# Relational graph layer followed by edge-masked multi-head attention and feed-forward

A Trainium2 kernel in raw Bass, and a series of changes to it. Each change is traced through the code, then its result is given.

The kernel runs 625 nodes as five tiles of 128 rows. TensorE counts edges per relation into PSUM windows, and ScalarE stores the counts as adjT with one s_adj increment per window. Ring units (z, m, cnt, wt, h2T, q, k, v) rotate through banks 5 to 7: TensorE fills a bank and increments s_unit, ScalarE and VectorE take out high and low parts, and VectorE frees the bank through s_ufree. Between units, gemm steps accumulate relation and bias terms into banks 0 to 4, and the attention steps then run scores, transposes and value matmuls per head. GpSimd fills constants and computes low parts, the Sync queue moves rows and weights, and explicit semaphores order everything.

## The inputs

The reference program's inputs, by name, type and shape:

~~~text
x: float32 [625, 512]
src: int32 [10000]
dst: int32 [10000]
edge_type_3: int32 [10000]
node_type_3: int32 [625]
L0_gnn_W_rel: float32 [3, 512, 512]
L0_gnn_b_rel: float32 [3, 512]
L0_gnn_W_self: float32 [3, 512, 512]
L0_gnn_b_self: float32 [3, 512]
L1_gnn_W_qkv: float32 [1536, 512]
L1_gnn_b_qkv: float32 [1536]
L1_gnn_W_ff: float32 [512, 512]
L1_gnn_b_ff: float32 [512]
~~~

## The kernel

This version passes the check below. Parts that the changes do not touch are left out, as marked.

~~~python
from contextlib import ExitStack
import concourse.bass as bass
from concourse import mybir
F32 = mybir.dt.float32
F32R = mybir.dt.float32r
F16 = mybir.dt.float16
F8 = mybir.dt.float8e4
U32 = mybir.dt.uint32
I32 = mybir.dt.int32
ALU = mybir.AluOpType
ACT = mybir.ActivationFunctionType
AX = mybir.AxisListType
P = 128
BIG = 1.0e30
EPS = 1e-5
EXACT16 = 2048
def gnn_kernel(nc, x_d, src_d, dst_d, etype_d, ntype_d, wrel_d, brel_d, wself_d, bself_d,
               wqkv_d, bqkv_d, wff_d, bff_d, out_d):
    N, D = x_d.shape
    E = src_d.shape[0]
    R = wrel_d.shape[0]
    T = wself_d.shape[0]
    DK = 64
    H = D // DK
    KD = D // P
    NT = -(-N // P)
    NP = NT * P
    LAST = N - (NT - 1) * P
    EVEN = LAST // 16 * 16
    EL = 125
    EC = E // EL
    WIN = 32
    NW = NP // WIN
    G, F = 6, 1
    PIPE_FROM, PIPE_OVER = 8, 11
    HALF = NP // 2
    NK = N + N % 2
    KEY_COLS = (HALF, NK - HALF)
    SORTED = NT + T - 1
    SP = SORTED * P
    KEYS = NT * R * WIN
    SCALE = float(DK) ** -0.5
    BG = 32
    BROWS = 2 * BG + R + T
    NS, NPR = 3, 6
    assert (N, D, E, R, T) == (625, 512, 10000, 3, 3) and EC * EL == E
    with ExitStack() as ctx:
        def sb(name, shape, dt):
            return ctx.enter_context(nc.sbuf_tensor(name, shape, dt))
        def sem(name):
            return ctx.enter_context(nc.semaphore(name))
# ... lines 52 to 89 left out
        Z_BYTES = 2 * KD * NP * 4
        W_BYTES = 2 * KD * D * 4
        RAW_BYTES = KD * D * 4
        ctx.enter_context(nc.sbuf_tensor("arena", [P, 167936 // 4], F32))
        arena0 = nc.sbuf_base - 167936
        def place(name, offset, shape, dt):
            return nc.alloc_sbuf_tensor_at(name, shape, dt, offset=arena0 + offset)
# ... lines 97 to 151 left out
        sorted_d = nc.dram_tensor("sorted_rows", [SP, D], F32, kind="Internal").ap()
        self_d = nc.dram_tensor("self_rows", [SP, D], F32, kind="Internal").ap()
        norm_hl = place("norm_hl", o_r4 + 35328, [P, 2, H, DK], F32R)
        banks = ctx.enter_context(nc.psum_tensor("banks", [P, 8, 512], F32))
# ... lines 156 to 229 left out
        def z_units(r):
            return [("z", r, dt, half) for dt in range(KD) for half in range(2)]
        schedule = z_units(0) + z_units(1)
        for it in range(NT):
            schedule += [("gemm", 0, it), ("m", it, 0), ("m", it, 1)]
        schedule += [("cnt", 0, 0), ("cnt", 1, 0)] + z_units(2)
        wt_units = [("wt", g, kt) for g in range(3) for kt in range(KD)]
        for it in range(NT):
            schedule += [("gemm", 1, it)] + wt_units[(0, 3, 6, 8, 10)[it]:(3, 6, 8, 10, 12)[it]]
        schedule += [("wt", 3, 0), ("wt", 3, 1)]
        for it in range(NT):
            schedule += [("gemm", 2, it), ("sum", it)]
            if it >= 2:
                schedule.append(("h2T", it - 2, 0))
            schedule.append(("ln", it))
# ... lines 245 to 250 left out
        number = {u: n for n, u in enumerate(ring)}
        def bank(u):
            return banks[:, 5 + number[u] % 3, :]
        pipe_side = {w: [] for w in range(NW)}
# ... lines 255 to 259 left out
        def pipe_bank(u):
            return banks[:, 2 + pipe_no[u] % 3, :]
        act_units = [u for u in ring if u[0] in ("z", "wt", "h2T", "q", "k")]
        act_done = {u: n + 1 for n, u in enumerate(act_units)}
        m_units = [u for u in ring if u[0] == "m"]
        def m_cols(part):
            return (0, 4 * P) if part == 0 else (4 * P, P)
        TURN, PV, RB, FF, FF_STEP = 3.2, 2.8, 10.8, 2.2, 0.3
# ... lines 268 to 288 left out
        KCOPY = [(a, hh) for a in range(KD) for hh in range(2)]
        KCOPY_DVE = [(a, 1) for a in range(KD - 2, KD)]
        KCOPY_POOL = [c for c in KCOPY if c not in KCOPY_DVE]
        def pv_place(it, a):
            return banks[:, 4, a * P:(a + 1) * P] if it < NT - 1 else banks[:, a, 0:P]
        def split_count(n):
            return 4 * min(n, KD) + 2 * max(n - KD, 0)
        WINDOW_CHUNKS, PICK, PICKED, BOUNDS, EDGE_KEYS, MASKS, BIASES = 3, 6, 7, 10, 11, 14, 16
        BIASES_IN = 9 * 16
        FILLS = 25
        RSUMS, SSUMS = NT * (R - 1), R * (NT - 1)
        b_raw = ybuf[0:BROWS, 0, :]
        block = ctx.enter_context(nc.Block())
        @block.sync
        def _(sp):
            sp.dma_start(edges_i[:, 1, :], dst_d.rearrange("(c p) -> c p", p=EL)).then_inc(s_dst, 16)
# ... lines 305 to 308 left out
            sp.dma_start(xs[0:EVEN, NT - 1, :], x_d[(NT - 1) * P:(NT - 1) * P + EVEN, :]).then_inc(s_x, 16)
            sp.dma_start(xs[EVEN:LAST, NT - 1, :], x_d[(NT - 1) * P + EVEN:N, :]).then_inc(s_x, 16)
            sp.wait_ge(s_x, 48)
            def self_weights(t):
                sp.dma_start(w_self[:, t * KD * D:(t + 1) * KD * D].rearrange("p (k n) -> p k n", k=KD),
                             wself_d[t].rearrange("(k p) n -> p k n", p=P)).then_inc(s_wself[t], 16)
            self_weights(0)
            sp.wait_ge(s_scat, 16 * NT)
            for half, (t0, t1) in enumerate(((0, 2), (2, SORTED))):
                sp.dma_start(hs[:, t0:t1, :], sorted_d[t0 * P:t1 * P, :].rearrange("(t p) d -> p t d", p=P)
                             ).then_inc(s_hs[half], 16)
            self_weights(1)
            self_weights(2)
            for q in range(R + 4):
# ... lines 323 to 328 left out
                elif q >= 2:
                    sp.wait_ge(s_unit, number[("wt", q - 2 - R, KD - 1)] + 1)
                if q < R:
                    w = wrel_d[q].rearrange("(k p) n -> p k n", p=P)
# ... lines 333 to 337 left out
            for it in range(NT):
                rows = P if it < NT - 1 else EVEN
                sp.wait_ge(s_fin, it + 1)
                sp.dma_start(out_d[it * P:it * P + rows, :], ybuf[0:rows, it % 2, :]).then_inc(s_out[it % 2], 16)
            it = NT - 1
            sp.dma_start(out_d[it * P + EVEN:N, :], ybuf[EVEN:LAST, it % 2, :]).then_inc(s_out[it % 2], 16)
            sp.wait_ge(s_out[0], 16 * (-(-NT // 2) + 1))
            sp.wait_ge(s_out[1], 16 * (NT // 2))
        @block.gpsimd
        def _(pool):
            nc.gpsimd.memset(ntype_i[:], 0).then_inc(s_fill, 1)
            nc.gpsimd.memset(xs[:, NT - 1, :], 0.0).then_inc(s_fill, 1)
            nc.gpsimd.memset(ident[:], 0.0).then_inc(s_fill, 1)
            pool.wait_ge(s_fill, 3)
            nc.gpsimd.affine_select(out=ident[:], in_=ident[:], compare_op=ALU.not_equal, fill=1.0, base=0,
# ... lines 353 to 365 left out
            pool.wait_ge(s_fill, 4)
            nc.gpsimd.tensor_copy(ident16[:], ident[:]).then_inc(s_fill, 1)
            nc.gpsimd.tensor_copy(ident_r[:], ident[:]).then_inc(s_ident, 1)
            nc.gpsimd.memset(zero_rows[:], 0.0).then_inc(s_fill, 1)
            nc.gpsimd.memset(ones[:], 1.0).then_inc(s_fill, 1)
# ... lines 371 to 376 left out
            nc.gpsimd.memset(full[:, 0:1], -1.0).then_inc(s_fill, 1)
            nc.gpsimd.affine_select(out=below[:], in_=ones[:], compare_op=ALU.is_gt, fill=0.0, base=0,
                                    pattern=[[1, P]], channel_multiplier=-1).then_inc(s_fill, 1)
            nc.gpsimd.memset(sel6[:], 0.0).then_inc(s_fill, 1)
            nc.gpsimd.memset(mask6[:], 0.0).then_inc(s_fill, 1)
            nc.gpsimd.memset(eps_c[:], EPS).then_inc(s_fill, 1)
            pool.wait_ge(s_fill, 20)
            for r in range(R):
                nc.gpsimd.memset(sel6[:, r, r:BROWS:BG], 1.0).then_inc(s_fill, 1)
            def weights_lo(q, kt):
                pool.wait_ge(s_whi, q + 1)
                nc.gpsimd.tensor_tensor(w_hl[q % 2][:, 1, kt], raw[q % 2][:, kt],
                                        w_hl[q % 2][:, 0, kt].bitcast(F32), ALU.subtract).then_inc(s_wlo, 1)
            pool.wait_ge(s_place, 1)
            pool.wait_ge(s_zero, 16)
# ... lines 392 to 408 left out
            for n, u in enumerate(m_units):
                _, it, part = u
                c0, cn = m_cols(part)
                pool.wait_ge(s_ln, n + 1)
                pool.wait_ge(s_ufree, number[u] + 1)
                nc.gpsimd.tensor_tensor(mask_add[:, it, c0:c0 + cn], mask_add[:, it, c0:c0 + cn],
                                        mlog[:, n % 2, 0:cn], ALU.subtract).then_inc(s_mask, 1)
            for kt in range(KD):
                weights_lo(2, kt)
            for it in range(NT):
                pool.wait_ge(s_bias, BIASES_IN)
                pool.wait_ge(s_y, it + 1)
                nc.gpsimd.tensor_tensor(xs[:, it, :], xs[:, it, :], bff_rows[:], ALU.add).then_inc(s_xb, 1)
            pool.wait_ge(s_xb, NT)
            for n, (a, hh) in enumerate(KCOPY_POOL):
# ... lines 424 to 427 left out
                nc.gpsimd.tensor_copy(k_lo[other:other + 64, 2 * a + hh, 0:NK],
                                      k_lo[me:me + 64, 2 * a + hh, 0:NK].bitcast(F32)).then_inc(s_kcl, 1)
            pool.wait_ge(s_kcl, len(KCOPY_POOL))
            for n in range(NT * KD):
                it, a = divmod(n, KD)
# ... lines 433 to 436 left out
        def _(act):
# ... lines 438 to 448 left out
            def weights_hi(q):
                act.wait_ge(s_raw[q % 2], 16 * (q // 2 + 1))
                if q < 2:
                    act.wait_ge(s_pipe, len(pipe))
                else:
                    act.wait_ge(s_gemm, q - 1)
                nc.scalar.activation(w_hl[q % 2][:, 0], raw[q % 2][:], ACT.Copy).then_inc(s_whi, 1)
            def standard_deviation(layer, t0, t1, count):
                act.wait_ge(s_var, count)
                nc.scalar.activation(rstd[:, layer, t0:t1, 0], mv[:, layer, t0:t1, 1], ACT.Sqrt,
                                     bias=eps_c[:]).then_inc(s_std, 1)
            def store_window(w):
                act.wait_ge(s_slot, G * (w + 1))
                nc.scalar.activation(adjT[:, :, :, w * WIN:(w + 1) * WIN],
                                     banks[:, w % 2, 0:NT * R * WIN].rearrange("p (t r i) -> p t r i", t=NT, r=R),
                                     ACT.Copy).then_inc(s_adj, 1)
            act.wait_ge(s_fill, FILLS)
            nc.scalar.activation(warm[:, 0:1], eps_c[:], ACT.Sqrt)
            act.wait_ge(s_x, 48)
# ... lines 468 to 472 left out
            def rows0(it):
                nc.scalar.activation(in0[:, it, :], xs[:, it, :], ACT.Relu, bias=shift[:, 0, it:it + 1],
                                     scale=rstd[:, 0, it, 1:2]).then_inc(s_y0, 1)
            def h16_hi(it):
                act.wait_ge(s_y0, it + 1)
                nc.scalar.activation(h16[:, 0, it, :], in0[:, it, :], ACT.Copy).then_inc(s_h16hi, 1)
            for it in range(NT):
                rows0(it)
            act.dma_start(bv_rows[:], bqkv_d[2 * D:3 * D].partition_broadcast(P)).then_inc(s_bias, 16)
            act.dma_start(bff_rows[:], bff_d.partition_broadcast(P)).then_inc(s_bias, 16)
            def unit_part(u):
                kind = u[0]
                if kind not in ("z", "wt", "h2T", "q", "k"):
                    return
                act.wait_ge(s_unit, number[u] + 1)
                if kind == "h2T":
                    it = u[1]
                    ins = nc.scalar.activation(h2T[:, 0, :, it * P:(it + 1) * P],
                                               bank(u).rearrange("p (k i) -> p k i", k=KD), ACT.Relu)
                elif kind == "z":
                    _, r, dt, half = u
                    if u == ("z", 0, 0, 0):
                        act.wait_ge(s_h16lo, NT)
                    if u == ("z", 1, 0, 0):
                        act.wait_ge(s_kept, 16 * SORTED)
                    ins = nc.scalar.activation(zT[r % 2][:, 0, dt, half * HALF:(half + 1) * HALF],
                                               bank(u)[:, 0:HALF], ACT.Copy)
                elif kind == "wt":
                    _, g, kt = u
                    if u == ("wt", 0, 0):
                        act.wait_ge(s_mask, len(m_units))
                    to = wqkvT[:, 0, kt, g * D:(g + 1) * D] if g < 3 else wffT[:, 0, kt, :]
                    ins = nc.scalar.activation(to, bank(u), ACT.Copy)
                else:
                    _, a, half = u
                    n = a if kind == "k" else KD + a
                    cn = KEY_COLS[half] if kind == "k" else HALF
                    if n == 0:
                        act.wait_ge(s_keys, BIASES)
                    if n >= 2:
                        act.wait_ge(s_qk, split_count(n - 1))
                    ins = nc.scalar.activation(qk_f[:, n % 2, half * HALF:half * HALF + cn], bank(u)[:, 0:cn],
                                               ACT.Identity, bias=bqk[:, n:n + 1],
                                               scale=-SCALE if kind == "q" else 1.0)
                ins.then_inc(s_uhi, 1)
            def pipe_copy(u):
                kind, t = u
                act.wait_ge(s_pipe, pipe_no[u] + 1)
                if kind == "turn":
                    to = hsT[:, t % 4]
                    if t >= 4:
                        act.wait_ge(s_pipe, pipe_no[("self", t - 4)] + 1)
                    ins = nc.scalar.activation(to, pipe_bank(u).rearrange("p (k i) -> p k i", k=KD), ACT.Copy)
                else:
                    ins = nc.scalar.activation(hs[:, t, :], pipe_bank(u), ACT.Copy)
                ins.then_inc(s_pcopy, 1)
            for w in range(NW):
# ... lines 530 to 533 left out
                if w == 4:
                    act.wait_ge(s_bias, BIASES_IN)
                    nc.scalar.activation(bhl[:], b_raw, ACT.Copy).then_inc(s_bhi, 1)
                if 9 <= w < 9 + NT:
                    h16_hi(w - 9)
            weights_hi(0)
            n_ln = 0
            for u in schedule:
# ... lines 542 to 552 left out
                if u[0] == "ln":
# ... lines 554 to 556 left out
                    if it >= 2:
                        act.wait_ge(s_unit, number[("h2T", it - 2, 0)] + 1)
                    nc.scalar.activation(ybuf[:, it % 2, :], xs[:, it, :], ACT.Identity, bias=shift[:, 1, it:it + 1],
                                         scale=rstd[:, 1, it, 1:2]).then_inc(s_y, 1)
# ... lines 561 to 574 left out
                if u[0] == "q" and u[2] == 1:
                    a = u[1]
                    act.wait_ge(s_uhi, act_done[u])
                    for hh in range(2):
                        me = 64 * hh
                        nc.scalar.activation(q_st[me:me + 64, 2 * a + hh, :], qk_f[me:me + 64, (KD + a) % 2, :],
                                             ACT.Copy).then_inc(s_qhi, 1)
            for step in attention:
                kind, n = step
# ... lines 584 to 611 left out
        def _(dve):
            links = [0]
            def chain(ins):
                links[0] += 1
                ins.then_inc(s_chain, 1)
                dve.wait_ge(s_chain, links[0])
# ... lines 618 to 628 left out
            def statistics(layer, it):
                chain(nc.vector.bn_stats(stats[:, it, :], xs[:, it, :]))
                return nc.vector.bn_aggr(mv[:, layer, it, :], stats[:, it, :])
# ... lines 632 to 657 left out
            def window_bounds():
                dve.wait_ge(s_prep, 4)
                brow = banks[0:1, 3, 0:2 * NW]
                chain(nc.vector.tensor_copy(bounds_f[:, 0:2, 0:NW], brow.rearrange("p (b w) -> p b w", b=2)))
                chain(nc.vector.scalar_tensor_tensor(out=bounds_f[:, 2, 0:NW], in0=bounds_f[:, 0, 0:NW], scalar=1.0,
                                                     in1=bounds_f[:, 1, 0:NW], op0=ALU.add, op1=ALU.max))
                chain(nc.vector.tensor_tensor(bounds_f[:, 3, 0:NW], bounds_f[:, 2, 0:NW], bounds_f[:, 0, 0:NW],
                                              ALU.subtract))
                chain(nc.vector.tensor_reduce(bounds_f[:, 3, NW:NW + 1], bounds_f[:, 3, 0:NW], AX.X, ALU.max))
                nc.vector.tensor_copy(bounds[:, 2, 0:NW + 1], bounds_f[:, 3, 0:NW + 1]).then_inc(s_keys, 1)
                nc.vector.tensor_copy(bounds[:, 0, 0:NW], bounds_f[:, 0, 0:NW]).then_inc(s_keys, 1)
                nc.vector.tensor_copy(bounds[:, 1, 0:NW], bounds_f[:, 2, 0:NW]).then_inc(s_keys, 1)
            def chunk_keys():
                nc.vector.tensor_copy(edge_keys[0:EL, :, 0:EC], banks[0:EL, 2, 192:192 + 2 * EC]
                                      .rearrange("p (k c) -> p k c", k=2)).then_inc(s_keys, 1)
            def node_types():
                dve.wait_ge(s_nodes, 32)
                nc.vector.tensor_copy(ntype_f[:], ntype_i[:]).then_inc(s_type, 1)
            def type_masks():
                dve.wait_ge(s_prep, 5)
                for t in range(T):
                    nc.vector.tensor_scalar(type_mask[:, :, t], banks[:, 4, 400:400 + NT], float(t), None,
                                            ALU.is_equal).then_inc(s_type, 1)
# ... lines 681 to 693 left out
            def tile_types():
                chain(nc.vector.tensor_scalar(tile_off[:, 0, :], tile_iota[0:1, :], type_base[0:1, 1:2], None,
                                              ALU.is_ge))
                chain(nc.vector.scalar_tensor_tensor(out=tile_off[:, 1, :], in0=tile_iota[0:1, :],
                                                     scalar=type_base[0:1, 2:3], in1=tile_off[:, 0, :],
                                                     op0=ALU.is_ge, op1=ALU.add))
                nc.vector.tensor_scalar(tile_off_i[:], tile_off[:, 1, :], float(KD * D), None, ALU.mult
                                        ).then_inc(s_place, 1)
            def masks():
                dve.wait_ge(s_fill, FILLS)
                dve.wait_ge(s_type, 1 + T)
                for g in range(3):
                    nc.vector.tensor_copy(mask6[:, :, g * BG + R:g * BG + R + T], type_mask[:]
                                          ).then_inc(s_keys, 1)
            def biases():
                dve.wait_ge(s_prep, 7)
                nc.vector.tensor_copy(bqk[:, 0:KD], banks[:, 5, KD:2 * KD]).then_inc(s_keys, 1)
                nc.vector.tensor_scalar(bqk[:, KD:2 * KD], banks[:, 5, 0:KD], -SCALE, None, ALU.mult
                                        ).then_inc(s_keys, 1)
            def factors(layer, t0, t1):
                chain(nc.vector.reciprocal(rstd[:, layer, t0:t1, 1], rstd[:, layer, t0:t1, 0]))
                nc.vector.scalar_tensor_tensor(out=shift[:, layer, t0:t1], in0=mv[:, layer, t0:t1, 0], scalar=-1.0,
                                               in1=rstd[:, layer, t0:t1, 1], op0=ALU.mult, op1=ALU.mult
                                               ).then_inc(s_factor, 1)
            def one_hots(to_row, to_key, row, key, w):
                nc.vector.tensor_scalar(to_row, iota[:, 0:P], -1.0, row, ALU.add, ALU.is_equal)
                return key_one_hot(to_key, key, w)
            def key_one_hot(to_key, key, w):
                return nc.vector.tensor_scalar(to_key, iota[:], float(KEYS * w), key, ALU.add, ALU.is_equal)
            def hot_group(w):
                par = w % 2
                if w >= 2:
                    dve.wait_ge(s_slot, G * (w - 1))
                nc.vector.tensor_tensor(row_hot[:, par], iota[:, 0:P].unsqueeze(1).broadcast_to([P, G, P]),
                                        picked_row[:, w * G:(w + 1) * G].unsqueeze(2).broadcast_to([P, G, P]),
                                        ALU.is_equal)
                for k in range(G):
                    n = w * G + k
                    key_one_hot(key_hot[:, par, k, :], picked[:, 1, n:n + 1], w).then_inc(s_hot, 1)
            def all_groups():
                with dve.If(widest > G):
                    dve.wait_ge(s_adj, NW)
                    for w in range(NW):
                        lo = dve.value_load(bounds[0:1, 0, w:w + 1], min_val=0, max_val=EC)
# ... lines 738 to 746 left out
                        counts = banks[:, w % 2, 0:KEYS].rearrange("p (t r i) -> p t r i", t=NT, r=R)
                        nc.vector.tensor_copy(adjT[:, :, :, w * WIN:(w + 1) * WIN], counts).then_inc(s_copied, 1)
                        dve.wait_ge(s_copied, w + 1)
                        nc.vector.tensor_tensor(
                            adjT_res[:, :, :, w * WIN:(w + 1) * WIN], counts, adjT[:, :, :, w * WIN:(w + 1) * WIN],
                            ALU.subtract, saturate=False).then_inc(s_stored, 1)
                nc.vector.engine_nop().then_inc(s_whole, 1)
            def unit_part(u):
                kind = u[0]
                b = bank(u)
                dve.wait_ge(s_unit, number[u] + 1)
                if u in act_done:
                    dve.wait_ge(s_uhi, act_done[u])
                if kind == "h2T":
                    it = u[1]
                    nc.vector.scalar_tensor_tensor(
                        out=h2T[:, 1, :, it * P:(it + 1) * P], in0=b.rearrange("p (k i) -> p k i", k=KD), scalar=0.0,
                        in1=h2T[:, 0, :, it * P:(it + 1) * P].bitcast(F32), op0=ALU.max, op1=ALU.subtract
                    ).then_inc(s_ufree, 1)
                elif kind == "cnt":
                    half = u[1]
                    cols = slice(half * HALF, (half + 1) * HALF)
                    lo_rows = slice(2 * BG, BROWS)
                    chain(nc.vector.tensor_copy(cnt6[:, cols], b[0:BROWS, 0:HALF]))
                    nc.vector.tensor_tensor(cnt6[lo_rows, cols], b[lo_rows, 0:HALF],
                                            cnt6[lo_rows, cols].bitcast(F32), ALU.subtract).then_inc(s_ufree, 1)
                elif kind == "z":
                    _, r, dt, half = u
                    cols = slice(half * HALF, (half + 1) * HALF)
                    nc.vector.tensor_tensor(zT[r % 2][:, 1, dt, cols], b[:, 0:HALF],
                                            zT[r % 2][:, 0, dt, cols].bitcast(F32), ALU.subtract
                                            ).then_inc(s_ufree, 1)
                elif kind == "wt":
                    _, g, kt = u
                    to = (lambda part: wqkvT[:, part, kt, g * D:(g + 1) * D]) if g < 3 else \
                         (lambda part: wffT[:, part, kt, :])
                    nc.vector.tensor_tensor(to(1), b, to(0).bitcast(F32), ALU.subtract).then_inc(s_ufree, 1)
                elif kind == "m":
                    _, it, part = u
# ... lines 786 to 791 left out
                    nc.vector.tensor_scalar(mask_add[:, it, c0:c0 + cn], b[:, 0:cn], 0.0, BIG,
                                            ALU.is_equal, ALU.mult).then_inc(s_ufree, 1)
                elif kind == "v":
                    jt = u[1]
                    dve.wait_ge(s_bias, BIASES_IN)
                    nc.vector.tensor_tensor(v_sb[:, jt, :], b, bv_rows[:], ALU.add).then_inc(s_ufree, 1)
                elif kind == "q":
                    nc.vector.engine_nop().then_inc(s_ufree, 1)
                    if u[2] == 1 and u[1] < KD - 1:
                        split_q(u[1])
                else:
                    nc.vector.engine_nop().then_inc(s_ufree, 1)
                    if u[2] == 1:
                        split_k(u[1])
            def split_q(a):
                f = qk_f[:, (KD + a) % 2, :]
                for hh in range(2):
                    me, other = 64 * hh, 64 - 64 * hh
                    dve.wait_ge(s_qhi, 2 * a + hh + 1)
                    nc.vector.tensor_tensor(q_st[other:other + 64, 2 * a + hh, :], f[me:me + 64],
                                            q_st[me:me + 64, 2 * a + hh, :].bitcast(F32), ALU.subtract
                                            ).then_inc(s_qk, 1)
            def split_k(a):
                f = qk_f[:, a % 2, 0:NK]
                for hh in range(2):
                    me = 64 * hh
                    nc.vector.tensor_copy(k_hi[me:me + 64, 2 * a + hh, 0:NK], f[me:me + 64]).then_inc(s_qk, 1)
                for hh in range(2):
                    me = 64 * hh
# ... lines 821 to 824 left out
                    if (a, hh) in KCOPY_DVE:
                        other = 64 - 64 * hh
                        dve.wait_ge(s_qk, 4 * a + hh + 3)
                        nc.vector.tensor_copy(k_lo[other:other + 64, 2 * a + hh, 0:NK],
                                              k_lo[me:me + 64, 2 * a + hh, 0:NK].bitcast(F32)).then_inc(s_kcd, 1)
            dve.wait_ge(s_keys, PICKED)
            dve.wait_ge(s_fill, 11)
# ... lines 832 to 841 left out
            ins.then_inc(s_var, 1)
            dve.wait_ge(s_fill, FILLS)
            sorted_places()
            dve.wait_ge(s_std, 1)
# ... lines 846 to 867 left out
            def relation_sum(n):
                jt, step = divmod(n, R - 1)
                if step:
                    dve.wait_ge(s_rsum, n)
                nc.vector.tensor_tensor(rel_sum[:, jt, :], adjT[:, jt, 0, :] if step == 0 else rel_sum[:, jt, :],
                                        adjT[:, jt, step + 1, :], ALU.add).then_inc(s_rsum, 1)
            def source_sum(n):
                r, step = divmod(n, NT - 1)
                if step:
                    dve.wait_ge(s_ssum, n)
                nc.vector.tensor_tensor(src_sum[:, r, :], adjT[:, 0, r, :] if step == 0 else src_sum[:, r, :],
                                        adjT[:, step + 1, r, :], ALU.add).then_inc(s_ssum, 1)
# ... lines 880 to 963 left out
        def _(pe):
            mm = nc.tensor.matmul
            PASSES = ((0, 0), (0, 1), (1, 0))
# ... lines 967 to 973 left out
            mm(banks[0:EC, 3, 64:64 + NW], win_c[:, 2:3].broadcast_to([NW, EC]), ident[0:NW, 0:NW], start=True,
               stop=True, skip_group_check=True).then_inc(s_prep, 1)
            pe.wait_ge(s_keys, PICK)
            for k in range(2):
# ... lines 978 to 988 left out
            pe.wait_ge(s_keys, PICKED)
            nc.tensor.transpose(banks[:, 4, 400:400 + NT], ntype_f[:], ident[0:NT, 0:NT]).then_inc(s_prep, 1)
            pe.sem_inc(s_taken, F)
            filled = pe.alloc_register(name="filled_pe")
            pe.reg_mov(filled, F)
            def first_chunks(w):
                if w >= 2:
                    pe.wait_ge(s_adj, w - 1)
                for k in range(G):
                    pe.wait_ge(s_hot, w * G + k + 1)
                    mm(banks[:, w % 2, 0:KEYS], row_hot[:, w % 2, k, :], key_hot[:, w % 2, k, :],
                       start=(k == 0), stop=True, skip_group_check=True).then_inc(s_slot, 1)
            first_chunks(0)
            pe.wait_ge(s_type, 1 + T)
            pe.wait_ge(s_fill, FILLS)
            for b in (5, 6, 7):
                mm(banks[:, b, NK - HALF:HALF], ident16[:], ident16[:, 0:NP - NK], start=True, stop=True)
            mm(banks[:, 4, 420:420 + NT * T], below[:], type_mask[:].rearrange("p n t -> p (n t)"), start=True,
               stop=True, skip_group_check=True)
            for it in range(NT):
                ins = mm(banks[:, 4, 420 + (it + 1) * T:420 + (NT + 1) * T].rearrange("p (n t) -> p n t", t=T), ones[:],
                         type_mask[:, it:it + 1, :].broadcast_to([P, NT - it, T]),
                         start=False, stop=True, skip_group_check=True)
            ins.then_inc(s_prep, 1)
            def all_chunks():
                with pe.If(widest > G):
                    pe.wait_ge(s_adj, NW)
                    for w in range(NW):
                        count = pe.value_load(bounds[0:1, 2, w:w + 1], min_val=1, max_val=EC)
# ... lines 1018 to 1021 left out
                        with pe.Fori(0, count, F):
                            pe.wait_ge(s_further, pe.snap(filled, min_val=1, max_val=1 << 20))
                            pe.reg_add(filled, filled, F)
                            for k in range(F):
                                mm(banks[:, w % 2, 0:KEYS], further_row[:, k, :], further_key[:, k, :],
                                   start=False, stop=True, skip_group_check=True).then_inc(s_taken, 1)
                        mm(banks[:, w % 2, 500:501], ident16[:], ident16[:, 0:1], start=False, stop=True,
                           skip_group_check=True).then_inc(s_again, 1)
            def pipe_unit(u):
                kind, t = u
# ... lines 1032 to 1034 left out
                if kind == "turn":
                    pe.wait_ge(s_hs[0 if t < 2 else 1], 16)
                    for kt in range(KD):
                        ins = nc.tensor.transpose(pipe_bank(u)[:, kt * P:(kt + 1) * P], hs[:, t, kt * P:(kt + 1) * P],
# ... lines 1039 to 1046 left out
            def take_bank(u):
                if number[u] == 0:
                    pe.wait_ge(s_adj, NW)
                    pe.wait_ge(s_whole, 1)
                    pe.wait_ge(s_keys, BIASES)
                if number[u] >= 3:
                    pe.wait_ge(s_ufree, number[u] - 2)
            def unit(u):
                kind = u[0]
# ... lines 1056 to 1061 left out
                    for kt in range(KD):
                        ins = nc.tensor.transpose(b[:, kt * P:(kt + 1) * P], rows[:, kt * P:(kt + 1) * P], ident[:])
                elif kind == "cnt":
                    half = u[1]
                    cols = slice(half * HALF, (half + 1) * HALF)
                    if half == 0:
                        pe.wait_ge(s_ssum, SSUMS)
                        pe.wait_ge(s_keys, MASKS)
                        pe.wait_ge(s_fill, FILLS)
                    for it in range(NT):
                        a, z = max(it * P, half * HALF), min((it + 1) * P, (half + 1) * HALF)
                        if a < z:
                            mm(b[0:BROWS, a - half * HALF:z - half * HALF], mask6[:, it, :],
                               ident16[:, a - it * P:z - it * P], start=(a == half * HALF), stop=False,
                               skip_group_check=True)
                    with pe.If(widest > EXACT16 // EL):
                        for r in range(R):
                            for jt in range(NT):
                                for part in (adjT_res, adjT):
                                    ins = mm(b[0:BROWS, 0:HALF], sel6[:, r, :], part[:, jt, r, cols], start=False,
                                             stop=(part is adjT and r == R - 1 and jt == NT - 1),
                                             skip_group_check=True)
                        ins.then_inc(s_unit, 1)
                    with pe.Else():
                        for r in range(R):
                            ins = mm(b[0:BROWS, 0:HALF], sel6[:, r, :], src_sum[:, r, cols], start=False,
                                     stop=(r == R - 1), skip_group_check=True)
                        ins.then_inc(s_unit, 1)
                    return
                elif kind == "z":
                    _, r, dt, half = u
                    cn = KEY_COLS[half]
                    cols = slice(half * HALF, half * HALF + cn)
                    if (r, dt, half) == (0, 0, 0):
                        pe.wait_ge(s_h16lo, NT)
                    feats = slice(dt * P, (dt + 1) * P)
                    pairs = [(p, jt) for jt in range(NT) for p in range(2)]
                    def add(adj, pick, start, stop):
                        for n, (p, jt) in enumerate(pick):
                            ins = mm(b[:, 0:cn], h16[:, p, jt, feats], adj[:, jt, r, cols],
                                     start=(start and n == 0), stop=(stop and n == len(pick) - 1),
                                     skip_group_check=True)
                        return ins
                    add(adjT, pairs[:-1], True, False)
                    with pe.If(widest > EXACT16 // EL):
                        add(adjT_res, pairs, False, False)
                    ins = add(adjT, pairs[-1:], False, True)
                elif kind == "m":
                    _, it, part = u
                    tiles = range(4) if part == 0 else range(4, NT)
                    items = [(r, jt) for jt in tiles for r in range(R)]
                    if u == m_units[0]:
                        pe.wait_ge(s_rsum, RSUMS)
                    with pe.If(widest > EXACT16 // EL):
                        for adj in (adjT, adjT_res):
                            for n, (r, jt) in enumerate(items):
                                rows = (jt - tiles[0]) * P
                                ins = mm(b[:, rows:rows + P], adj[:, jt, r, it * P:(it + 1) * P], ident16[:],
                                         start=(adj is adjT and n == 0),
                                         stop=(adj is adjT_res and n == len(items) - 1), skip_group_check=True)
                        ins.then_inc(s_unit, 1)
                    with pe.Else():
                        for jt in tiles:
                            rows = (jt - tiles[0]) * P
                            ins = mm(b[:, rows:rows + P], rel_sum[:, jt, it * P:(it + 1) * P], ident16[:],
                                     start=(jt == tiles[0]), stop=(jt == tiles[-1]), skip_group_check=True)
                        ins.then_inc(s_unit, 1)
                    return
                elif kind == "wt":
                    _, g, kt = u
                    q = R + g
                    pe.wait_ge(s_raw[q % 2], 16 * (q // 2 + 1))
                    for o in range(4):
                        ins = nc.tensor.transpose(b[:, o * P:(o + 1) * P], raw[q % 2][:, o, kt * P:(kt + 1) * P],
                                                  ident[:])
                elif kind in ("q", "k"):
                    _, a, half = u
                    o = (0 if kind == "q" else D) + a * P
                    cn = KEY_COLS[half]
                    if u == ("k", 0, 0):
                        pe.wait_ge(s_ufree, number[("h2T", NT - 1, 0)] + 1)
                    n = 0
                    for kt in range(KD):
                        for pw, ph in PASSES:
                            ins = mm(b[:, 0:cn], wqkvT[:, pw, kt, o:o + P],
# ... lines 1147 to 1149 left out
                else:
                    pe.wait_ge(s_ufree, number[("h2T", u[1], 0)] + 1)
                    ins = gemm(b, h2T, u[1], wqkvT, 2 * D, D)
                ins.then_inc(s_unit, 1)
            def gemm(to, lhs, it, weights, c0, cn, start=True):
                n = 0
                for kt in range(KD):
                    for pl, pw in PASSES:
                        ins = mm(to, lhs[:, pl, kt, it * P:(it + 1) * P], weights[:, pw, kt, c0:c0 + cn],
                                 start=(start and n == 0), stop=(n == 3 * KD - 1), skip_group_check=True)
                        n += 1
                return ins
# ... lines 1162 to 1178 left out
            for u in schedule:
# ... lines 1180 to 1182 left out
                    unit(u)
                    continue
                _, r, it = u
                if it == 0:
                    pe.wait_ge(s_wlo, KD * (r + 1))
                    pe.wait_ge(s_ufree, number[("z", r, KD - 1, 1)] + 1)
                if r == 1:
                    if it == 0:
                        pe.wait_ge(s_blo, 1)
                        pe.wait_ge(s_ufree, number[("cnt", 1, 0)] + 1)
                    mm(banks[:, it, :], cnt6[:, it * P:(it + 1) * P], bhl[:], start=False, stop=False,
                       skip_group_check=True)
                ins = gemm(banks[:, it, :], zT[r % 2], it, w_hl[r % 2], 0, D, start=(r == 0))
                if r == R - 1:
                    ins.then_inc(s_acc, 1)
                elif it == NT - 1:
                    ins.then_inc(s_gemm, 1)
            for step in attention:
                kind, n = step
                if kind == "score":
# ... lines 1203 to 1206 left out
                    if n == 0:
                        pe.wait_ge(s_kcp, 2 * KD)
                        pe.wait_ge(s_kcl, len(KCOPY_POOL))
                        pe.wait_ge(s_kcd, len(KCOPY_DVE))
                    if n >= 2:
                        pe.wait_ge(s_smax, n - 1)
# ... lines 1213 to 1218 left out
                elif kind == "turn":
                    pe.wait_ge(s_exp, (4 * n + 3) // NT + 1)
                    if n == 0:
                        pe.wait_ge(s_ufree, len(ring))
                    if n >= 2:
                        pe.wait_ge(s_pta if n % 2 == 0 else s_ptd, n // 2)
                    for i in range(4):
                        h, jt = divmod(4 * n + i, NT)
                        rows = P if h < (NT - 1) * H else LAST
                        ins = nc.tensor.transpose(banks[:, 5 + n % 2, i * P:i * P + rows],
                                                  p_sb[0:rows, h % NPR, jt * P:(jt + 1) * P], ident[0:rows, 0:rows])
                    ins.then_inc(s_tr, 1)
                elif kind == "pv":
                    it, a = divmod(n, KD)
                    f = ((2 * n + 2) * NT - 1) // 4
                    pe.wait_ge(s_pta, (f + 2) // 2)
                    pe.wait_ge(s_ptd, (f + 1) // 2)
                    if a == 0 and it == NT - 1:
                        pe.wait_ge(s_smax, NT * H)
                    elif a == 0 and it >= 1:
                        pe.wait_ge(s_msg, KD * it)
                    for jt in range(NT):
                        for hh in range(2):
                            s = ((2 * n + hh) * NT + jt) % (NT * H)
                            h = 2 * a + hh
                            rows = P if it < NT - 1 else LAST
                            ins = mm(pv_place(it, a)[64 * hh:64 * hh + 64, 0:rows],
                                     v_sb[:, jt, h * DK:(h + 1) * DK], pT[:, s, 0:rows],
                                     start=(jt == 0), stop=(jt == NT - 1), skip_group_check=True)
                    ins.then_inc(s_pv, 1)
                elif kind == "rb":
                    pe.wait_ge(s_norm, n + 1)
                    if n >= 1:
                        pe.wait_ge(s_fin, n)
# ... lines 1253 to 1271 left out
def load_bounds(eng, nc, bounds, row, nw, last):
    _, values = nc.values_load_multi_w_load_instructions(
        bounds[0:1, row, 0:nw], engines=(eng.engine,), min_val=0, max_val=last,
        skip_runtime_bounds_check_because="the vector engine clamped them")
    return values
INPUTS = ["x", "src", "dst", "edge_type_3", "node_type_3", "L0_gnn_W_rel", "L0_gnn_b_rel", "L0_gnn_W_self",
          "L0_gnn_b_self", "L1_gnn_W_qkv", "L1_gnn_b_qkv", "L1_gnn_W_ff", "L1_gnn_b_ff"]
def kernel(**inputs):
# ... lines 1280 to 1284 left out
    for name in INPUTS:
        a = np.ascontiguousarray(inputs[name])
        arrays[f"in_{name}_dram"] = a
        args.append(nc.dram_tensor(f"in_{name}_dram", a.shape, mybir.dt.from_np(a.dtype), kind="ExternalInput").ap())
    shape = inputs["x"].shape
    args.append(nc.dram_tensor("out_0_dram", shape, F32, kind="ExternalOutput").ap())
# ... lines 1291 to 1294 left out
~~~

## The check

Each version is built for the chip and then run in the instruction-level simulator with its race detector on. The run must end, and the outputs must be finite and agree with the reference within bounds. A version can fail by a data race (a PSUM bank conflict among them), a semaphore race, a deadlock, NaN or inf, wrong values, a read of memory that it has not written, or a refusal by the build. The simulator fills memory that was never written with NaN and refuses most reads of bytes that still belong to an earlier tile.

## Change 1, to the kernel above

~~~diff
--- before.py
+++ after.py
@@ -1224,9 +1224,8 @@
                         pe.wait_ge(s_pta if n % 2 == 0 else s_ptd, n // 2)
                     for i in range(4):
                         h, jt = divmod(4 * n + i, NT)
-                        rows = P if h < (NT - 1) * H else LAST
-                        ins = nc.tensor.transpose(banks[:, 5 + n % 2, i * P:i * P + rows],
-                                                  p_sb[0:rows, h % NPR, jt * P:(jt + 1) * P], ident[0:rows, 0:rows])
+                        ins = nc.tensor.transpose(banks[:, 5 + n % 2, i * P:(i + 1) * P],
+                                                  p_sb[:, h % NPR, jt * P:(jt + 1) * P], ident[:])
                     ins.then_inc(s_tr, 1)
                 elif kind == "pv":
                     it, a = divmod(n, KD)
@@ -1241,9 +1240,8 @@
                         for hh in range(2):
                             s = ((2 * n + hh) * NT + jt) % (NT * H)
                             h = 2 * a + hh
-                            rows = P if it < NT - 1 else LAST
-                            ins = mm(pv_place(it, a)[64 * hh:64 * hh + 64, 0:rows],
-                                     v_sb[:, jt, h * DK:(h + 1) * DK], pT[:, s, 0:rows],
+                            ins = mm(pv_place(it, a)[64 * hh:64 * hh + 64],
+                                     v_sb[:, jt, h * DK:(h + 1) * DK], pT[:, s, :],
                                      start=(jt == 0), stop=(jt == NT - 1), skip_group_check=True)
                     ins.then_inc(s_pv, 1)
                 elif kind == "rb":
~~~

The change makes the last node tile's attention transposes and value matmuls run on all 128 query rows, instead of only the first LAST rows. Two things are to be checked: whether rows LAST to P of every p_sb slot that these transposes read hold written, finite values, and whether all P columns of every pT slot read by the value matmuls have been written and are ordered before that read.

Heads 32 to 39 belong to the last query tile, and `h % NPR` takes them through all six p_sb slots. In the version it starts from, `rows` is P for every h below 32, so the transposes of heads 26 to 31 already read all 128 rows of each slot. Rows 113 to 127 were therefore filled, with values that reached stored outputs of nodes 497 to 511. A row that a last-tile head leaves alone keeps them. `pe.wait_ge(s_exp, (4 * n + 3) // NT + 1)` counts every head through the last one group n reads.

Groups n = 40 to 49 are exactly the last tile's forty transposes. Each now writes all 512 columns of bank 5 or 6, behind the `n // 2` copies that free it. Tiles 0 to 3 were read over `0:P`, so all forty pT slots hold 128 written columns.

At value step n = 19, f = 49 and both waits ask for 25, which covers all fifty groups. Banks 0 to 3 are released by `pe.wait_ge(s_smax, NT * H)`. Each output column uses only its own pT column, and the stores end at LAST.

Verdict: it passes the check.

Result: the version passed the check.

## Change 2, to the kernel above

~~~diff
--- before.py
+++ after.py
@@ -235,7 +235,7 @@
         schedule += [("cnt", 0, 0), ("cnt", 1, 0)] + z_units(2)
         wt_units = [("wt", g, kt) for g in range(3) for kt in range(KD)]
         for it in range(NT):
-            schedule += [("gemm", 1, it)] + wt_units[(0, 3, 6, 8, 10)[it]:(3, 6, 8, 10, 12)[it]]
+            schedule += [("gemm", 1, it)] + wt_units[3 * it:3 * it + 3]
         schedule += [("wt", 3, 0), ("wt", 3, 1)]
         for it in range(NT):
             schedule += [("gemm", 2, it), ("sum", it)]
@@ -295,7 +295,7 @@
             return 4 * min(n, KD) + 2 * max(n - KD, 0)
         WINDOW_CHUNKS, PICK, PICKED, BOUNDS, EDGE_KEYS, MASKS, BIASES = 3, 6, 7, 10, 11, 14, 16
         BIASES_IN = 9 * 16
-        FILLS = 25
+        FILLS = 27
         RSUMS, SSUMS = NT * (R - 1), R * (NT - 1)
         b_raw = ybuf[0:BROWS, 0, :]
         block = ctx.enter_context(nc.Block())
@@ -380,6 +380,8 @@
             nc.gpsimd.memset(sel6[:], 0.0).then_inc(s_fill, 1)
             nc.gpsimd.memset(mask6[:], 0.0).then_inc(s_fill, 1)
             nc.gpsimd.memset(eps_c[:], EPS).then_inc(s_fill, 1)
+            for z in zT:
+                nc.gpsimd.memset(z[:, 1, :, NK:NP].bitcast(F32), 0.0).then_inc(s_fill, 1)
             pool.wait_ge(s_fill, 20)
             for r in range(R):
                 nc.gpsimd.memset(sel6[:, r, r:BROWS:BG], 1.0).then_inc(s_fill, 1)
@@ -495,8 +497,9 @@
                         act.wait_ge(s_h16lo, NT)
                     if u == ("z", 1, 0, 0):
                         act.wait_ge(s_kept, 16 * SORTED)
-                    ins = nc.scalar.activation(zT[r % 2][:, 0, dt, half * HALF:(half + 1) * HALF],
-                                               bank(u)[:, 0:HALF], ACT.Copy)
+                    cn = KEY_COLS[half]
+                    ins = nc.scalar.activation(zT[r % 2][:, 0, dt, half * HALF:half * HALF + cn],
+                                               bank(u)[:, 0:cn], ACT.Copy)
                 elif kind == "wt":
                     _, g, kt = u
                     if u == ("wt", 0, 0):
@@ -506,7 +509,7 @@
                 else:
                     _, a, half = u
                     n = a if kind == "k" else KD + a
-                    cn = KEY_COLS[half] if kind == "k" else HALF
+                    cn = KEY_COLS[half]
                     if n == 0:
                         act.wait_ge(s_keys, BIASES)
                     if n >= 2:
@@ -772,8 +775,9 @@
                                             cnt6[lo_rows, cols].bitcast(F32), ALU.subtract).then_inc(s_ufree, 1)
                 elif kind == "z":
                     _, r, dt, half = u
-                    cols = slice(half * HALF, (half + 1) * HALF)
-                    nc.vector.tensor_tensor(zT[r % 2][:, 1, dt, cols], b[:, 0:HALF],
+                    cn = KEY_COLS[half]
+                    cols = slice(half * HALF, half * HALF + cn)
+                    nc.vector.tensor_tensor(zT[r % 2][:, 1, dt, cols], b[:, 0:cn],
                                             zT[r % 2][:, 0, dt, cols].bitcast(F32), ALU.subtract
                                             ).then_inc(s_ufree, 1)
                 elif kind == "wt":
@@ -1001,8 +1005,6 @@
             first_chunks(0)
             pe.wait_ge(s_type, 1 + T)
             pe.wait_ge(s_fill, FILLS)
-            for b in (5, 6, 7):
-                mm(banks[:, b, NK - HALF:HALF], ident16[:], ident16[:, 0:NP - NK], start=True, stop=True)
             mm(banks[:, 4, 420:420 + NT * T], below[:], type_mask[:].rearrange("p n t -> p (n t)"), start=True,
                stop=True, skip_group_check=True)
             for it in range(NT):
~~~

The change narrows the zT and qk_f writes to KEY_COLS, drops the bank pre-fill matmuls, adds two zT memsets with FILLS raised to 27, and regroups the wt units. Two things are to be checked: whether columns NK to NP of both parts of zT are written before gemm reads them, and whether every qk_f column read by the q_st copies and split_q has been written.

`KEY_COLS` is (320, 306). For half 1 the ScalarE copy now writes columns 320 to 625 of part 0 of zT, and VectorE writes the same columns of part 1. The two memsets name `z[:, 1, :, NK:NP]`, which is columns 626 to 639 of part 1. No printed line writes those fourteen columns of part 0 any more.

`gemm` reads `lhs[:, pl, kt, it * P:(it + 1) * P]`. Tiles 0 to 3 stop at column 511, but tile 4 takes columns 512 to 639. PASSES begins with (0, 0), so the first matmul of `("gemm", 0, 4)`, at kt = 0, reads part 0 of zT[0] across the fourteen columns that were never written as zT. The check refuses that read.

qk_f has a second gap. Its copies now end at column 625 for q as well, while the q_st copies and split_q take the full width, 640 columns. It is met later: q copies have n >= 4 and wait on s_qk for k splits, and `("k", 0, 0)` waits for the last h2T, which is made long after the relation-0 gemms.

Verdict: it reads memory that it has not written, or goes out of bounds.

Result: the version read memory that it had not written, or went out of bounds.

~~~text
RuntimeError: Attempt to read data for sbuf tensor zT_even_52 (id: 47) accessed memory that's potentially conflicting with
  - in0_88 (line 96, 
~~~

## Change 3, to the kernel above

~~~diff
--- before.py
+++ after.py
@@ -235,7 +235,7 @@
         schedule += [("cnt", 0, 0), ("cnt", 1, 0)] + z_units(2)
         wt_units = [("wt", g, kt) for g in range(3) for kt in range(KD)]
         for it in range(NT):
-            schedule += [("gemm", 1, it)] + wt_units[(0, 3, 6, 8, 10)[it]:(3, 6, 8, 10, 12)[it]]
+            schedule += [("gemm", 1, it)] + wt_units[3 * it:3 * it + 3]
         schedule += [("wt", 3, 0), ("wt", 3, 1)]
         for it in range(NT):
             schedule += [("gemm", 2, it), ("sum", it)]
@@ -772,8 +772,9 @@
                                             cnt6[lo_rows, cols].bitcast(F32), ALU.subtract).then_inc(s_ufree, 1)
                 elif kind == "z":
                     _, r, dt, half = u
-                    cols = slice(half * HALF, (half + 1) * HALF)
-                    nc.vector.tensor_tensor(zT[r % 2][:, 1, dt, cols], b[:, 0:HALF],
+                    cn = KEY_COLS[half]
+                    cols = slice(half * HALF, half * HALF + cn)
+                    nc.vector.tensor_tensor(zT[r % 2][:, 1, dt, cols], b[:, 0:cn],
                                             zT[r % 2][:, 0, dt, cols].bitcast(F32), ALU.subtract
                                             ).then_inc(s_ufree, 1)
                 elif kind == "wt":
~~~

The change regroups the wt units three per gemm and narrows the vector engine's write of the low part of zT to KEY_COLS columns. Two things are to be checked: whether columns NK to NP of zT's part 1 are written before gemm reads the last tile, and whether the regrouped wt units still get their raw loads and ring banks without a circular wait.

ScalarE still writes part 0 of zT over all HALF columns of each half. Part 1 is written by VectorE's subtraction alone, and with `KEY_COLS` = (320, 306) its half 1 now covers columns 320 to 625. Columns 626 to 639 of part 1 have no writer left; the diff adds no fill for them.

`gemm` reads columns 512 to 639 for it = 4, and PASSES is (0, 0), (0, 1), (1, 0). At kt = 0 of `("gemm", 0, 4)` the first two matmuls read part 0, which is whole. The third takes `lhs[:, 1, 0, 512:640]` of zT[0] and covers the fourteen unwritten columns. The wait on `number[("z", r, KD - 1, 1)] + 1` only proves that the narrow writes are done, so the read meets memory that was never written as zT.

The wt slices become 0:3, 3:6, 6:9, 9:12 and an empty one, with the unit order unchanged. Only three units move ahead of one gemm each. The third-group load waits for `("wt", 0, 3)`, which stays ahead, so no circle arises. All these units stand behind the relation-0 gemms in the schedule.

Verdict: it reads memory that it has not written, or goes out of bounds.

Result: the version read memory that it had not written, or went out of bounds.

~~~text
RuntimeError: Attempt to read data for sbuf tensor zT_even_52 (id: 47) accessed memory that's partially uninitialized
~~~

## Change 4, to the kernel above

~~~diff
--- before.py
+++ after.py
@@ -235,7 +235,7 @@
         schedule += [("cnt", 0, 0), ("cnt", 1, 0)] + z_units(2)
         wt_units = [("wt", g, kt) for g in range(3) for kt in range(KD)]
         for it in range(NT):
-            schedule += [("gemm", 1, it)] + wt_units[(0, 3, 6, 8, 10)[it]:(3, 6, 8, 10, 12)[it]]
+            schedule += [("gemm", 1, it)] + wt_units[3 * it:3 * it + 3]
         schedule += [("wt", 3, 0), ("wt", 3, 1)]
         for it in range(NT):
             schedule += [("gemm", 2, it), ("sum", it)]
@@ -295,7 +295,7 @@
             return 4 * min(n, KD) + 2 * max(n - KD, 0)
         WINDOW_CHUNKS, PICK, PICKED, BOUNDS, EDGE_KEYS, MASKS, BIASES = 3, 6, 7, 10, 11, 14, 16
         BIASES_IN = 9 * 16
-        FILLS = 25
+        FILLS = 27
         RSUMS, SSUMS = NT * (R - 1), R * (NT - 1)
         b_raw = ybuf[0:BROWS, 0, :]
         block = ctx.enter_context(nc.Block())
~~~

The change regroups the wt units three per gemm and raises the constant FILLS from 25 to 27. Two things are to be checked: whether the wt units, in their new schedule positions, still find their raw buffers loaded and their ring banks free without a circular wait, and whether the increments of s_fill reach the count that every wait on FILLS requires.

The slices `3 * it:3 * it + 3` yield units 0:3, 3:6, 6:9, 9:12 and an empty one, so the order of the twelve wt units is kept. Unit 8, `("wt", 2, 0)`, moves ahead of one gemm. It has q = 5 and needs `s_raw[1]` at 48; that load waits for `("wt", 0, 3)`, unit 3, which still stands earlier. For a wt unit, `take_bank` waits only for the unit three places back. No circle lies here.

The printed increments of s_fill all stand on GpSimd ahead of `pool.wait_ge(s_place, 1)`, the last three being the sel6 memsets. `pool.wait_ge(s_fill, 20)`, which stands before they write into sel6, fits the zero fill of sel6 as the twentieth; mask6, eps_c and these three then make 25, the old FILLS, and the diff adds no `.then_inc(s_fill, 1)`. The count stops at 25, against 27 asked.

ScalarE stops at `act.wait_ge(s_fill, FILLS)` before its warm-up Sqrt, TensorE after `first_chunks(0)`, and VectorE ahead of `sorted_places()`. GpSimd goes on to `pool.wait_ge(s_place, 1)`, which VectorE increments in `sorted_places`. VectorE waits for two fills from GpSimd and GpSimd waits for VectorE, so neither moves again.

Verdict: it deadlocks.

Result: the version deadlocked.

~~~text
DeadlockException: Deadlock detected!
simulate(): machine quiescent with 41 timeline(s) still parked — deadlock:
  core 0 I-1021: parked on SemWait { wait: SyncWait { sync_type: semaphore, id: 100, ant_name: Some("s_fill"), wait_mode: sem_ge_imm, wait_value: Some(27), wait_reg: None }, receive_overhead_ns: 11 }
  core 0 I-115: parked on SemWait { wait: SyncWait { sync_type: semaphore, id: 130, ant_name: Some("s_scat"), wait_mode: sem_ge_imm, wait_value: Some(80), wait_reg: None }, receive_overhead_ns: 0 }
  core 0 I-194: parked on SemWait { wait: SyncWait { sync_type: semaphore, id: 125, ant_name: Some("s_place"), wait_mode: sem_ge_imm, wait_value: Some(1), wait_reg: None }, receive_overhead_ns: 8 }
[cut]
~~~
